# A change to a kernel

A Trainium2 kernel in raw Bass. Each change is traced through the code before it is run; then its result is given, and at the end why.

## The inputs

The reference program's inputs, by name, type and shape:

~~~text
x: float32 [625, 256]
src: int32 [10000]
dst: int32 [10000]
edge_type_16: int32 [10000]
edge_weight: float32 [10000]
edge_weight1: float32 [10000, 1]
node_vec: float32 [625]
L0_gnn_W0: float32 [512, 256]
L0_gnn_b0: float32 [256]
L0_gnn_W1: float32 [512, 256]
L0_gnn_b1: float32 [256]
L0_gnn_W2: float32 [512, 256]
L0_gnn_b2: float32 [256]
L0_gnn_Wf: float32 [1024, 256]
L0_gnn_bf: float32 [256]
L1_gnn_weight: float32 [16, 256, 256]
L1_gnn_gate_weight: float32 [16, 256, 1]
L2_gnn_Wp: float32 [128, 256]
L2_gnn_bp: float32 [128]
L2_gnn_W1: float32 [256, 128]
L2_gnn_b1: float32 [256]
L2_gnn_W2: float32 [256, 128]
L2_gnn_b2: float32 [256]
L3_gnn_gat_w: float32 [256, 256]
L3_gnn_gat_a_src: float32 [4, 64]
L3_gnn_gat_a_tgt: float32 [4, 64]
L3_gnn_gat_b: float32 [256]
L3_gnn_ln_local_g: float32 [256]
L3_gnn_ln_local_b: float32 [256]
L3_gnn_ln_global_g: float32 [256]
L3_gnn_ln_global_b: float32 [256]
L3_gnn_ln2_g: float32 [256]
L3_gnn_ln2_b: float32 [256]
L3_gnn_in_proj_w: float32 [512, 256]
L3_gnn_conv_w: float32 [256, 4]
L3_gnn_conv_b: float32 [256]
L3_gnn_x_proj_w: float32 [48, 256]
L3_gnn_dt_proj_w: float32 [256, 16]
L3_gnn_dt_proj_b: float32 [256]
L3_gnn_A_log: float32 [256, 16]
L3_gnn_D_param: float32 [256]
L3_gnn_out_proj_w: float32 [256, 256]
L3_gnn_wl: float32 [256, 256]
L3_gnn_wg: float32 [256, 256]
L3_gnn_ff1_w: float32 [512, 256]
L3_gnn_ff1_b: float32 [512]
L3_gnn_ff2_w: float32 [256, 512]
L3_gnn_ff2_b: float32 [256]
~~~

## The kernel

This version passes the check below. Parts that the changes do not touch are left out, as marked.

~~~python
from contextlib import ExitStack
import numpy as np
import concourse.bass as bass
from concourse import mybir
ALU = mybir.AluOpType
ACT = mybir.ActivationFunctionType
F32 = mybir.dt.float32
F16 = mybir.dt.float16
BF16 = mybir.dt.bfloat16
I32 = mybir.dt.int32
AX_X = mybir.AxisListType.X
ds = bass.ds
N = 625
T = 125
NT = N // T
E = 10000
ET = E // T
D = 256
C = D // 128
R = 16
Q = 128
NH, FH = 4, 64
NS = 16
RK = 16
DB = RK + 2 * NS
K4 = 4
EPS = 1e-5
BANK = 512
FAR = -1.0e30
PC = {}
# ... lines 31 to 35 left out
PCOLS = at
ROW = {name: i for i, name in enumerate(["bf", "b1", "b2", "a_src", "gat_b", "lnl_g", "lnl_b", "lng_g", "lng_b",
                                         "ln2_g", "ln2_b", "ff2_b"])}
NROW = len(ROW)
WSCALE = 256.0
GT = 4
GROUPS = ET // GT
LOW = NT // 2
UN = 4
RING = 2 * GT
EARLY = 3
X_ROWS = list(range(RK)) * 2 + list(range(RK, DB)) * 3
# ... lines 48 to 54 left out
def pieces(lo, hi):
    out = []
    while lo < hi:
        end = min(hi, (lo // BANK + 1) * BANK)
        out.append((lo, end))
        lo = end
    return out
def gnn_kernel(nc, x_in, edge_int, edge_flt, noise, pcols_in, rows_in, w0_in, w1_in, gw_in, w2_in, w3_in, xw_in, dtw_in,
               out, table):
    ctx = ExitStack()
    with ctx:
        def sb(name, shape, dt=F32):
            return ctx.enter_context(nc.sbuf_tensor(name, shape, dt))
        sems = {}
        def S(name):
            if name not in sems:
                sems[name] = ctx.enter_context(nc.semaphore(name))
            return sems[name]
        ident = sb("ident", [128, 128])
        ones = sb("ones", [128, 1])
        iota = sb("iota", [128, N], F16)
        pcol = sb("pcol", [128, 1])
        ncol = sb("ncol", [128, NT])
# ... lines 78 to 82 left out
        hn = sb("hn", [T, NT, D])
        CT = sb("CT", [T, NT, N])
# ... lines 85 to 100 left out
        half = sb("half", [128, 2])
        atgt = sb("atgt", [128, NH])
        gw_sb = sb("gw_sb", [128, C * R])
        zero = sb("zero", [128, T], F16)
        pick = sb("pick", [128, 2 * NS], BF16)
        span = sb("span", [ET, 2])
        spans = sb("spans", [1, 3, GROUPS])
# ... lines 108 to 110 left out
        PS = ctx.enter_context(nc.psum_tensor("PS", [128, 8 * BANK], F32))
        def a0(lo, n, rows_=128):
            return A0[0:rows_, lo:lo + n]
        def a1(lo, n, rows_=128):
            return A1[0:rows_, lo:lo + n]
        def cut(ap, k):
            return ap.rearrange("p (k n) -> p k n", k=k)
        ohd = A0[0:T, 0:ET * N // 2].bitcast(F16)
        wl0 = [a1(1024 * l, 1024).rearrange("p (k n) -> p k n", k=4) for l in range(3)]
        wf = a1(3072, 2048).rearrange("p (k n) -> p k n", k=8)
        hTs = [cut(a1(5120 + 1250 * l, 1250), C) for l in range(4)]
        g = cut(a1(10120, NT * D, T), NT)
        ohs = A1[0:T, 17025:17025 + RING * N // 2].bitcast(F16).rearrange("p (j n) -> p j n", j=RING)
        tmp = cut(a1(11400, 1250), C)
        idxf = a1(13900, ET, T)
        rcB = a1(12650, N)
        zB = a1(13275, N)
        CTn = cut(a1(13900, NT * N, T), NT)
# ... lines 129 to 135 left out
        GR = 40
        GG = 4
# ... lines 138 to 158 left out
        P = a0(0, 12500, T).rearrange("p (s h n) -> p s h n", s=NT, h=NH)
        V = a0(12500, 5000, T).rearrange("p (j h n) -> p j h n", j=2, h=NH)
# ... lines 161 to 163 left out
        projn = a1(0, NT * NH * 65, T).rearrange("p (s h f) -> p s h f", s=NT, h=NH)
        hl = cut(a1(3378, NT * D, T), NT)
        sa = cut(a1(5938, NT * D, T), NT)
        sb_ = cut(a1(7218, NT * D, T), NT)
        ha = cut(a1(8498, NT * D, T), NT)
        ssrc = small[:, 0:20].rearrange("p (s h) -> p s h", s=NT)
        mx = small[:, 20:25]
        m1 = small[:, 25:26]
        gm = small[:, 26:27]
        den = small[:, 30:50].rearrange("p (s h) -> p s h", s=NT)
        PT = A1[0:T, 7218:7218 + 1563].bitcast(F16)[:, 0:NT * N].rearrange("p (s n) -> p s n", s=NT)
        hn16 = A1[0:T, 8782:8782 + 1280].bitcast(F16).rearrange("p (k s n) -> p k s n", k=2, s=NT)
        xsT = hT
        xcp = cut(a1(18400, 1256), C)
        zT = cut(a0(23125, 1250), C)
        xc = cut(a0(12500, 1250), C)
        dbc = a0(13750, N)
        parts = A0[:, 24632:24632 + 313].bitcast(BF16)[:, 0:N]
        rest = a0(21875, N)
        xw = cut(a0(24375, C * 128), C)
        dt = cut(a0(14375, 1250), C)
        dtx = cut(a0(15625, 1250), C)
        dBx = cut(a0(16875, 1250), 2)
        hs = cut(a0(18125, 1250), 2)
        Cs = cut(a0(19375, 1250), 2)
# ... lines 189 to 201 left out
        def row(name):
            i = ROW[name]
            src = rows_early[:, i:i + 1, :] if i < EARLY else rows_late[:, i - EARLY:i - EARLY + 1, :]
            return src[0:T].to_broadcast([T, NT, D])
        def pc(name, c=0):
            return pcols[:, PC[name] + c:PC[name] + c + 1]
        def W(name, n):
            return w3[:, W3[name]:W3[name] + n]
        def nat(b, s):
            return PS[0:T, b * BANK + s * D:b * BANK + s * D + D]
        def nat_all(b):
            return PS[0:T, b * BANK:b * BANK + NT * D].rearrange("p (s n) -> p s n", s=NT)
        def adjacency(lo, hi):
            return PS[0:T, 128 * lo:128 * hi].rearrange("p (b n) -> p b n", n=128)[:, :, 0:T]
        def squares(flat, lo, hi):
            return flat[:, T * lo:T * hi].rearrange("p (b n) -> p b n", n=T)
        def tr(b, c, rows_=128):
            return PS[0:rows_, (b + 2 * c) * BANK:(b + 2 * c) * BANK + N]
        POOL_TILES, DVE_TILES, P_ORDER = (0, 3), (1, 2, 4), (1, 0, 2, 3, 4)
# ... lines 221 to 238 left out
            def store_rows(r, j):
                sp.wait_ge(S("y_act"), r + 1)
                sp.wait_ge(S("y_dve"), r + 1)
                sp.dma_start(table[ds(r, 1)].rearrange("r (p s) n -> p (r s) n", s=NT),
                             ystage[:, j % 2]).then_inc(S(f"y_stored{j % 2}"), 16)
# ... lines 244 to 263 left out
        def _(pool):
# ... lines 265 to 272 left out
            pool.wait_ge(S("idx_ready"), 1)
            pool.wait_ge(S("table_ready"), 1)
            for t in range(ET):
                if t >= GR:
                    pool.wait_ge(S("lo_ready"), t - GR + 1)
                pool.indirect_dma_start(gath[t % GR], None, table.rearrange("r n f -> (r n) f"),
                                        bass.IndirectOffsetOnAxis(idx[:, t:t + 1], 0)
                                        ).then_inc(S(f"gathered{t % GR // GG}"), 16)
            for s in POOL_TILES:
                pool.wait_ge(S(f"e_exp{s}"), 1)
                pool.tensor_tensor(P[:, s], P[:, s], CT[:, s:s + 1].to_broadcast([T, NH, N]), ALU.mult
                                   ).then_inc(S("p_pool"), 1)
            for n in range(NS):
                for c in range(C):
                    k = C * n + c
                    pool.wait_ge(S("scanned"), k + 1)
                    pool.wait_ge(S("C_ready"), n + 1)
                    if k >= 2:
                        pool.wait_ge(S("y_added"), k - 1)
                    pool.tensor_tensor(hc[:, c], hss[n % 2][:, c], Cs[:, n % 2], ALU.mult).then_inc(S("hc_ready"), 1)
        @block.scalar
        def _(act):
            count = [0]
            def link(ins):
                count[0] += 1
                ins.then_inc(S("act_chain"), 1)
                act.wait_ge(S("act_chain"), count[0])
            def norm_sqrt(k):
                act.wait_ge(S("var_ready"), k)
                act.activation(sd[:, :], ve[:, :], ACT.Sqrt).then_inc(S("std_ready"), 1)
# ... lines 303 to 315 left out
            def relu_transposed(k, dst):
                act.wait_ge(S("tr_done"), k)
                for c in range(C):
                    act.activation(dst[:, c], PS[:, 2 * c * BANK:2 * c * BANK + 640]
                                   .rearrange("p (s n) -> p s n", s=NT)[:, :, 0:T], ACT.Relu
                                   ).then_inc(S("hT_ready"), 1)
# ... lines 322 to 329 left out
            def high_weights(i, j):
                act.wait_ge(S(f"wr_in{j % 4}"), 16 * (i + j // 4 + 1))
                act.activation(w16[j % 4][:, 0], wring[:, j % 4], ACT.Copy, scale=WSCALE
                               ).then_inc(S("whigh_ready"), 1)
            def two_rows(i, j):
                act.wait_ge(S("y_mm"), i * 4 + j + 1)
                if j >= 2 or not isinstance(i, int) or i:
                    act.wait_ge(S(f"y_stored{j % 2}"), 16 * (i * 2 + j // 2))
                for s in range(2):
                    last = act.activation(ystage[:, j % 2, s], nat(3 * (j % 2), s), ACT.Copy,
                                          scale=gate[:, s, ds(i * 4 + j, 1)])
                last.then_inc(S("y_act"), 1)
# ... lines 342 to 390 left out
            def add_source(s):
                if s >= 2:
                    act.wait_ge(S("max_done"), s - 1)
                for h in range(NH):
                    last = act.activation(V[:, s % 2, h], stgt[:, h], ACT.Identity, bias=ssrc[:, s, h:h + 1])
                last.then_inc(S("v_ready"), 1)
# ... lines 397 to 409 left out
            for c in range(C):
                act.wait_ge(S("conv_done"), c + 1)
                act.activation(xc[:, c], xc[:, c], ACT.Silu, bias=pc("conv_b", c)).then_inc(S("xc_ready"), 1)
            act.wait_ge(S("dbc_mm"), 1)
            act.activation(dbc, PS[:, 5 * BANK:5 * BANK + N], ACT.Copy).then_inc(S("dbc_ready"), 1)
            act.activation(parts, PS[:, 5 * BANK:5 * BANK + N], ACT.Copy).then_inc(S("dbc_ready"), 1)
            act.activation(Aneg[:, :, :], pcols[:, PC["A_log"]:PC["A_log"] + C * NS]
                           .rearrange("p (c n) -> p c n", c=C), ACT.Exp).then_inc(S("A_exp"), 1)
            act.wait_ge(S("gm_ready"), 1)
            for s in (0, 1, 3, 2, 4):
                if s == 2:
                    act.wait_ge(S("sp_abs"), 1)
                    act.activation(hs, dBx, ACT.Exp, scale=-1.0).then_inc(S("sp_exp"), 1)
                act.activation(P[:, s], P[:, s], ACT.Exp, bias=gm).then_inc(S(f"e_exp{s}"), 1)
            act.wait_ge(S("sp_w"), 1)
            act.activation(Cs, hc, ACT.Ln).then_inc(S("sp_ln"), 1)
            act.wait_ge(S("attT_mm"), 1)
            act.activation(attT, PS[0:FH + 1, 0:NH * N], ACT.Copy).then_inc(S("attT_ready"), 1)
            act.wait_ge(S("elu_in"), 1)
            act.activation(sb_, sb_, ACT.Exp).then_inc(S("elu_exp"), 1)
            norm_sqrt(5)
            act.wait_ge(S("dt_ready"), 1)
            act.wait_ge(S("A_ready"), 1)
            for n in range(NS):
# ... lines 434 to 440 left out
                if n >= 2:
                    act.wait_ge(S("hc_ready"), C * (n - 1))
                act.activation(Cs[:, n % 2], tr(2, 0), ACT.Copy).then_inc(S("C_ready"), 1)
            act.wait_ge(S("yn_mm"), 1)
            act.activation(yn, nat_all(0), ACT.Copy).then_inc(S("yn_ready"), 1)
            norm_sqrt(6)
            for k, dst in ((5, hlT), (6, haT)):
                act.wait_ge(S("tr_done"), k)
                for c in range(C):
                    act.activation(dst[:, c], PS[:, 2 * c * BANK:2 * c * BANK + 640]
                                   .rearrange("p (s n) -> p s n", s=NT)[:, :, 0:T], ACT.Copy
                                   ).then_inc(S("hT_ready"), 1)
            act.wait_ge(S("g2_mm"), 1)
            act.activation(gt, nat_all(4), ACT.Sigmoid).then_inc(S("gt_ready"), 1)
# ... lines 455 to 464 left out
        def _(pe):
            mm = pe.matmul
            def transposes(src, k):
                for c in range(C):
                    for s in range(NT):
                        last = pe.transpose(PS[:, 2 * c * BANK + 128 * s:2 * c * BANK + 128 * s + T],
                                            src[:, s, 128 * c:128 * c + 128], ident[0:T, 0:T])
                last.then_inc(S("tr_done"), 1)
            def rows_product(bank, lT, r, first):
                for s in range(NT):
                    last = mm(nat(bank, s), lT[:, s * T:s * T + T], r, start=first and s % 2 == 0, stop=False,
                              skip_group_check=True)
                return last
            def wide(out_at, rows_, ops):
                for lo, hi in pieces(out_at, out_at + N):
                    for i, (l, r) in enumerate(ops):
                        last = mm(PS[0:rows_, lo:hi], l, r[:, lo - out_at:hi - out_at],
                                  start=i == 0, stop=i == len(ops) - 1)
                return last
# ... lines 484 to 496 left out
            def for_reached(i, u, add):
                if u == 0:
                    pe.load(reached_regs, reached[0:1, ds(i * UN, UN)])
                reached_reg = reached_regs[(NT + 2) * u:]
                for half_, tiles in enumerate((range(LOW), range(LOW, NT))):
                    with pe.If_ne(reached_reg[NT + half_], 0):
                        for d in tiles:
                            with pe.If_ne(reached_reg[d], 0):
                                add(d)
            def clear(banks, rows_):
                for b in banks:
                    mm(PS[0:T, b * BANK:(b + 1) * BANK], zero[0:T, :], iota[0:T, 0:BANK], start=True, stop=False,
                       skip_group_check=True)
            def close(at_):
                return mm(PS[0:T, at_:at_ + 16], zero[0:T, :], iota[0:T, 0:16], start=False, stop=False,
                          skip_group_check=True)
            def add_edges(i, u, sources):
                def add(d):
                    for j in range(GT):
                        onehot = ohd[:, ds(i * (UN * GT * N) + ((GT * u + j) * N + d * T), T)]
                        for s in range(NT):
                            at_ = d * 128 + s * 640
                            for src_ in sources[j]:
                                mm(PS[0:T, at_:at_ + T], src_[:, s * T:s * T + T], onehot, start=False,
                                   stop=False, skip_group_check=True)
                for_reached(i, u, add)
            pe.wait_ge(S("zero_ready"), 1)
            clear(range(7), T)
            pe.sem_inc(S("ohs_used"), RING)
            with pe.Fori(0, GROUPS // UN) as i:
                for u in range(UN):
                    pe.wait_ge(S("onehots"), 2 * GT * (i * UN + u + 1))
                    add_edges(i, u, [[ohs[:, (GT * u + j) % RING]] for j in range(GT)])
                    close(0).then_inc(S("ohs_used"), GT)
            close(0).then_inc(S("adjacency_done"), 1)
            pe.wait_ge(S("CT_act"), 1)
            pe.wait_ge(S("CT_dve"), 1)
            pe.wait_ge(S("ones_ready"), 1)
            wide(0, 128, [(ones[0:T, :].to_broadcast([T, 128]), CT[:, s]) for s in range(NT)]).then_inc(S("cnt_mm"), 1)
            pe.wait_ge(S("w0_in"), 16)
            pe.wait_ge(S("cnt_used"), 1)
            for l in range(3):
                h, w = hTs[l], wl0[l]
                if l:
                    pe.wait_ge(S("hT_ready"), 2 + C * l)
                for s in range(NT):
                    for c in range(C):
                        last = mm(nat(0, s), h[:, c, s * T:s * T + T], w[:, 2 + c], start=c == 0, stop=c == C - 1)
                last.then_inc(S("g_mm"), 1)
                pe.wait_ge(S("wd_ready"), l + 1)
                pe.wait_ge(S("g_ready"), l + 1)
                pe.wait_ge(S("CTn_ready"), 1)
                for m in range(C):
                    wide((3 + 2 * m) * BANK, 128,
                         [(w[:, c, 128 * m:128 * m + 128], h[:, c]) for c in range(C)] +
                         [(g[:, s, 128 * m:128 * m + 128], CTn[:, s]) for s in range(NT)]
                         ).then_inc(S("pre_mm"), 1)
            pe.wait_ge(S("hT_ready"), 8)
            for s in range(NT):
                for k in range(4 * C):
                    last = mm(nat(0, s), hTs[k // C][:, k % C, s * T:s * T + T], wf[:, k],
                              start=k == 0, stop=k == 4 * C - 1)
            last.then_inc(S("l0_mm_done"), 1)
            pe.wait_ge(S("hn_ready"), 2)
            transposes(hn, 2)
            pe.wait_ge(S("hT_ready"), 10)
            pe.wait_ge(S("params_in"), 64)
            def spread(c, s):
                return hT[:, c].rearrange("p (n s) -> p s n", s=NT)[:, s]
# ... lines 566 to 571 left out
            def relation(i, j, first):
                pe.wait_ge(S("wlow_ready"), i * 4 + j + 1)
                if not first:
                    pe.wait_ge(S("y_act"), i * 4 + j - 1)
                    pe.wait_ge(S("y_dve"), i * 4 + j - 1)
                parts_ = ((0, 0), (0, 1), (1, 0))
                for s in range(NT):
                    for c in range(C):
                        for k, (a, b) in enumerate(parts_):
                            last = mm(nat(3 * (j % 2), s), hT16[:, a, c, s], w16[j][:, b, c],
                                      start=c + k == 0, stop=c + k == C + 1)
                last.then_inc(S("y_mm"), 1)
# ... lines 584 to 587 left out
                    relation(i, j, False)
            pe.wait_ge(S("y_act"), R)
            pe.wait_ge(S("y_dve"), R)
            clear(range(7), T)
            pe.sem_inc(S("wohs_used"), RING)
            with pe.Fori(0, GROUPS // UN) as i:
                for u in range(UN):
                    pe.wait_ge(S("wonehots"), GT * (i * UN + u + 1))
                    add_edges(i, u, [[wohs[(GT * u + j) % RING][:, k] for k in range(2)] for j in range(GT)])
                    close(0).then_inc(S("wohs_used"), GT)
            close(0).then_inc(S("adjacency_done"), 1)
            pe.wait_ge(S("AwT_act"), 1)
            pe.wait_ge(S("AwT_dve"), 1)
            clear(range(3), T)
            pe.sem_inc(S("split_free"), RING)
            with pe.Fori(0, GROUPS // UN) as i:
                for u in range(UN):
                    pe.wait_ge(S("hi_ready"), GT * (i * UN + u + 1))
                    pe.wait_ge(S("lo_ready"), GT * (i * UN + u + 1))
                    def add(d):
                        for j in range(GT):
                            for k in range(2):
                                mm(PS[0:T, d * D:d * D + D],
                                   ohd[:, ds(i * (UN * GT * N) + ((GT * u + j) * N + d * T), T)],
                                   hilo[(GT * u + j) % RING][:, k], start=False, stop=False, skip_group_check=True)
                    for_reached(i, u, add)
                    close(0).then_inc(S("split_free"), GT)
            def along_columns(col):
                for s in range(NT):
                    last = pe.transpose(PS[0:T, 3 * BANK + s * 128:3 * BANK + s * 128 + T],
                                        col[:, s:s + 1].to_broadcast([T, T]), ident[0:T, 0:T])
                last.then_inc(S("keyB_mm"), 1)
# ... lines 620 to 671 left out
            for m in range(2 * C):
                last = wide(2 * m * BANK, 128, [(inw[:, c, 128 * m:128 * m + 128], xsT[:, c]) for c in range(C)])
            last.then_inc(S("in_mm"), 1)
            pe.wait_ge(S("mx_ready"), 1)
            pe.wait_ge(S("xcp_ready"), 2)
            pe.transpose(PS[0:T, 0:T], m1.to_broadcast([T, T]), ident[0:T, 0:T]).then_inc(S("mxT"), 1)
            pe.wait_ge(S("xc_ready"), 2)
            pe.wait_ge(S("zT_ready"), 2)
            pe.wait_ge(S("xw_in"), 16)
            wide(5 * BANK, 128, [(xw[:, c], xc[:, c]) for c in range(C)]).then_inc(S("dbc_mm"), 1)
            pe.wait_ge(S("dbc_ready"), 2)
            for m in range(C):
                last = wide(5 * BANK + N * m, 128, [(dtw[:, 128 * m:128 * m + 128], dbc[0:RK])])
            last.then_inc(S("dt_mm"), 1)
            started = set()
            for k, s in enumerate(P_ORDER):
                if s in POOL_TILES:
                    pe.wait_ge(S("p_pool"), POOL_TILES.index(s) + 1)
# ... lines 690 to 707 left out
            def add_states(n):
                for c in range(C):
                    pe.wait_ge(S("hc_ready"), C * n + c + 1)
                    for lo, hi in pieces(0, N):
                        last = mm(tr(4, c)[:, lo:hi], ident[:, :], hc[:, c, lo:hi],
                                  start=n == 0, stop=n == NS - 1, skip_group_check=True)
                    last.then_inc(S("y_added"), 1)
# ... lines 715 to 766 left out
        def _(dve):
            count = [0]
            def link(ins):
                count[0] += 1
                ins.then_inc(S("dve_chain"), 1)
                dve.wait_ge(S("dve_chain"), count[0])
            def norm(src, dst, k, g=None, b=None, middle=None):
                for s in range(NT):
                    last = dve.bn_stats(st[:, s], src[:, s])
                link(last)
                for s in range(NT):
                    last = dve.bn_aggr(mv[:, s], st[:, s])
                link(last)
                dve.tensor_scalar(ve[:, :], mv[:, :, 1], EPS, None, ALU.add).then_inc(S("var_ready"), 1)
                dve.wait_ge(S("std_ready"), k)
                link(dve.reciprocal(rstd[:, :], sd[:, :]))
                link(dve.tensor_tensor(sd[:, :], rstd[:, :], rstd[:, :], ALU.mult))
                link(dve.tensor_tensor(sd[:, :], sd[:, :], ve[:, :], ALU.mult))
                link(dve.tensor_scalar(sd[:, :], sd[:, :], -0.5, 1.5, ALU.mult, ALU.add))
                link(dve.tensor_tensor(rstd[:, :], rstd[:, :], sd[:, :], ALU.mult))
                for s in range(NT):
                    if g is None:
                        last = dve.tensor_scalar(dst[:, s], src[:, s], mv[:, s, 0:1], rstd[:, s:s + 1],
                                                 ALU.subtract, ALU.mult)
                    else:
                        last = dve.scalar_tensor_tensor(middle[:, s], src[:, s], mv[:, s, 0:1], g[:, s],
                                                        ALU.subtract, ALU.mult)
                if g is not None:
                    link(last)
                    for s in range(NT):
                        last = dve.scalar_tensor_tensor(dst[:, s], middle[:, s], rstd[:, s:s + 1], b[:, s],
                                                        ALU.mult, ALU.add)
                return last
# ... lines 800 to 826 left out
            with dve.Fori(0, ET // RING) as i:
                for j in range(RING):
# ... lines 829 to 832 left out
                    dve.tensor_scalar(ohs[:, j], iota[0:T, :], edgef[:, 0, ds(t, 1)], None, ALU.is_equal
                                      ).then_inc(S("onehots"), 1)
            dve.wait_ge(S("w0_in"), 16)
            for l in range(3):
                dve.tensor_tensor(wl0[l][:, 0:2], wl0[l][:, 0:2], wl0[l][:, 2:4], ALU.subtract
                                  ).then_inc(S("wd_ready"), 1)
            dve.wait_ge(S("adjacency_done"), 1)
            dve.tensor_copy(squares(CTf, 12, 25), adjacency(12, 25)).then_inc(S("CT_dve"), 1)
            dve.wait_ge(S("cnt_mm"), 1)
            link(dve.tensor_scalar(rcB, tr(0, 0), 1.0, None, ALU.max))
            dve.tensor_scalar(zB, tr(0, 0), 1.0, None, ALU.min).then_inc(S("cnt_used"), 1)
            link(dve.reciprocal(rcB, rcB))
            dve.wait_ge(S("CT_dve"), 1)
            dve.tensor_tensor(CTn, CT[:, :, :], A1[0:T, 12650:12650 + N].rearrange("p (s n) -> p s n", s=1)
                              .to_broadcast([T, NT, N]), ALU.mult).then_inc(S("CTn_ready"), 1)
            link(dve.tensor_reduce(deg[:, :], CT[:, :, :], AX_X, ALU.add))
            dve.wait_ge(S("params_in"), 64)
# ... lines 850 to 872 left out
            def low_weights(i, j):
                dve.wait_ge(S("whigh_ready"), i * 4 + j + 1)
                dve.scalar_tensor_tensor(w16[j % 4][:, 1], wring[:, j % 4], WSCALE, w16[j % 4][:, 0],
                                         ALU.mult, ALU.subtract).then_inc(S("wlow_ready"), 1)
            def three_rows(i, j):
                dve.wait_ge(S("y_mm"), i * 4 + j + 1)
                if j >= 2 or not isinstance(i, int) or i:
                    dve.wait_ge(S(f"y_stored{j % 2}"), 16 * (i * 2 + j // 2))
                dve.tensor_tensor(ystage[:, j % 2, 2:5], nat_all(3 * (j % 2))[:, 2:5],
                                  gate[:, 2:5, ds(i * 4 + j, 1)].to_broadcast([T, 3, D]), ALU.mult
                                  ).then_inc(S("y_dve"), 1)
# ... lines 884 to 940 left out
            last.then_inc(S("PT_ready"), 1)
            dve.tensor_scalar(far, CT[:, :, :], 0.0, FAR, ALU.is_equal, ALU.mult).then_inc(S("far_ready"), 1)
            dve.wait_ge(S("rows_late_in"), 16)
            dve.wait_ge(S("projn_ready"), 1)
            sa4 = sa.rearrange("p s (h f) -> p s h f", h=NH)
            asrc = row("a_src").rearrange("p s (h f) -> p s h f", h=NH)
            link(dve.tensor_tensor(sa4, projn[:, :, :, 0:FH], asrc, ALU.mult))
            dve.tensor_reduce(ssrc, sa4, AX_X, ALU.add).then_inc(S("ssrc_ready"), 1)
            dve.memset(xcp[:, :, 0:3], 0.0)
            dve.wait_ge(S("far_ready"), 1)
            for s in range(NT):
                dve.wait_ge(S("v_ready"), s + 1)
                link(dve.scalar_tensor_tensor(P[:, s], V[:, s % 2], 0.2, V[:, s % 2], ALU.mult, ALU.max))
                dve.tensor_tensor_reduce(out=P[:, s], in0=P[:, s],
                                         in1=far[:, s:s + 1].to_broadcast([T, NH, N]), scale=1.0, scalar=-3.0e38,
                                         op0=ALU.add, op1=ALU.max, accum_out=mx[:, s:s + 1]
                                         ).then_inc(S("max_done"), 1)
            dve.wait_ge(S("max_done"), NT)
            dve.tensor_reduce(m1, mx, AX_X, ALU.max).then_inc(S("mx_ready"), 1)
            for c in range(C):
                dve.wait_ge(S("xcp_ready"), c + 1)
                link(dve.tensor_scalar(xc[:, c], xcp[:, c, 0:N], pc("conv_w", K4 * c), None, ALU.mult))
                for k in range(1, K4):
                    last = dve.scalar_tensor_tensor(xc[:, c], xcp[:, c, k:k + N], pc("conv_w", K4 * c + k), xc[:, c],
                                                    ALU.mult, ALU.add)
                    if k < K4 - 1:
                        link(last)
                last.then_inc(S("conv_done"), 1)
                if c == 0:
                    dve.wait_ge(S("mxT"), 1)
                    link(dve.tensor_reduce(gm, PS[0:T, 0:T], AX_X, ALU.max))
                    dve.tensor_scalar(gm, gm, -1.0, None, ALU.mult).then_inc(S("gm_ready"), 1)
            dve.wait_ge(S("A_exp"), 1)
            dve.tensor_scalar(Aneg[:, :, :], Aneg[:, :, :], -1.0, None, ALU.mult).then_inc(S("A_ready"), 1)
            def times_edges(s):
                dve.wait_ge(S(f"e_exp{s}"), 1)
                dve.tensor_tensor(P[:, s], P[:, s], CT[:, s:s + 1].to_broadcast([T, NH, N]), ALU.mult
                                  ).then_inc(S("p_dve"), 1)
            times_edges(DVE_TILES[0])
            dve.wait_ge(S("dt_mm"), 1)
            for c in range(C):
                last = dve.tensor_scalar(dtx[:, c], PS[:, 5 * BANK + N * c:5 * BANK + N * c + N], pc("dt_b", c), None,
                                         ALU.add)
            last.then_inc(S("dt_read"), 1)
            dve.wait_ge(S("dt_read"), 1)
            dve.scalar_tensor_tensor(dBx, dtx, -1.0, dtx, ALU.mult, ALU.max).then_inc(S("sp_abs"), 1)
            link(dve.tensor_scalar(dt, dtx, 0.0, None, ALU.max))
            dve.wait_ge(S("dbc_ready"), 2)
            link(dve.tensor_tensor(rest, dbc, parts, ALU.subtract))
            link(dve.tensor_copy(parts[64:128], rest[64:128]))
# ... lines 991 to 994 left out
            dve.wait_ge(S("sp_exp"), 1)
            dve.tensor_scalar(hc, hs, 1.0, None, ALU.add).then_inc(S("sp_w"), 1)
            dve.wait_ge(S("sp_w"), 1)
            link(dve.scalar_tensor_tensor(dBx, hc, -1.0, hs, ALU.add, ALU.subtract))
# ... lines 999 to 1008 left out
            for s in range(NT):
                last = dve.tensor_tensor(sa4[:, s], att[:, s, :, 0:FH],
                                         den[:, s].rearrange("p (h f) -> p h f", f=1).to_broadcast([T, NH, FH]),
                                         ALU.mult)
            last.then_inc(S("att_used"), 1)
            dve.wait_ge(S("att_used"), 1)
            link(dve.tensor_tensor(sa, sa, hn[:, :, :], ALU.add))
            link(dve.tensor_tensor(sa, sa, row("gat_b"), ALU.add))
            dve.tensor_scalar(sb_, sa, 0.0, None, ALU.min).then_inc(S("elu_in"), 1)
            link(dve.tensor_scalar(sa, sa, 0.0, None, ALU.max))
            dve.wait_ge(S("elu_exp"), 1)
            link(dve.scalar_tensor_tensor(sa, sb_, -1.0, sa, ALU.add, ALU.add))
            norm(sa, hl, 5, row("lnl_g"), row("lnl_b"), hl).then_inc(S("hl_ready"), 1)
            dve.wait_ge(S("dt_ready"), 1)
            def inputs(n, c):
                dve.wait_ge(S("B_mm"), n + 1)
                if n >= 2:
                    dve.wait_ge(S("scanned"), C * (n - 2) + c + 1)
                dve.tensor_tensor(dBxs[n % 2][:, c], dtx[:, c], tr(0, 0), ALU.mult).then_inc(S("B_used"), 1)
            for c in range(C):
                inputs(0, c)
# ... lines 1030 to 1045 left out
            for c in range(C):
                dve.wait_ge(S("y_added"), C * (NS - 1) + c + 1)
                link(dve.scalar_tensor_tensor(xc[:, c], xc[:, c], pc("D", c), tr(4, c), ALU.mult, ALU.add))
                dve.tensor_tensor(xc[:, c], xc[:, c], zT[:, c], ALU.mult).then_inc(S("yT_ready"), 1)
            dve.wait_ge(S("back_mm"), 1)
            dve.tensor_tensor(sa, hn[:, :, :], nat_all(4), ALU.add).then_inc(S("back_used"), 1)
            dve.wait_ge(S("back_used"), 1)
            norm(sa, ha, 6, row("lng_g"), row("lng_b"), ha).then_inc(S("ha_ready"), 1)
            dve.wait_ge(S("ha_ready"), 1)
            link(dve.tensor_tensor(sa, hl, ha, ALU.subtract))
            link(dve.tensor_tensor(x[:, :, :], x[:, :, :], row("ln2_b"), ALU.add))
            dve.wait_ge(S("gt_ready"), 1)
            link(dve.tensor_tensor(sa, sa, gt, ALU.mult))
            dve.tensor_tensor(hf, sa, ha, ALU.add).then_inc(S("hf_ready"), 1)
            dve.wait_ge(S("hf_ready"), 1)
            link(dve.tensor_tensor(sa, hf, row("ff2_b"), ALU.add))
# ... lines 1062 to 1064 left out
def kernel(x, src, dst, edge_type_16, edge_weight, edge_weight1, node_vec, L1_gnn_weight, L1_gnn_gate_weight, **w):
# ... lines 1066 to 1068 left out
    def edges(a):
        return np.asarray(a).reshape(ET, T).T
    def chunks(a):
        a = np.asarray(a)
        return a.reshape(-1, 128, a.shape[1]).transpose(1, 0, 2).reshape(128, -1)
    def vec(name):
        return f[name].reshape(-1, 128).T
# ... lines 1076 to 1099 left out
    args = [nc.dram_tensor("in_" + name, a.shape, mybir.dt.from_np(a.dtype), kind="ExternalInput").ap()
            for name, a in arrays.items()]
    out = nc.dram_tensor("out_x", (N, D), F32, kind="ExternalOutput").ap()
    table = nc.dram_tensor("table", (R, N, D), F32, kind="Internal").ap()
# ... lines 1104 to 1106 left out
~~~

## The check

Each version is built for the chip and then run in the instruction-level simulator with its race detector on. The run must end, and the outputs must be finite and agree with the reference within bounds. A version can fail by a data race, a semaphore race, a deadlock, NaN or inf, wrong values, a read of memory that it has not written, or a refusal by the build. The simulator fills memory that was never written with NaN and refuses most reads of bytes that still belong to an earlier tile.

## Change 1, to the kernel above

~~~diff
--- before.py
+++ after.py
@@ -71,7 +71,7 @@
                 sems[name] = ctx.enter_context(nc.semaphore(name))
             return sems[name]
         ident = sb("ident", [128, 128])
-        ones = sb("ones", [128, 1])
+        ones = sb("ones", [128, 1], F16)
         iota = sb("iota", [128, N], F16)
         pcol = sb("pcol", [128, 1])
         ncol = sb("ncol", [128, NT])
@@ -101,7 +101,7 @@
         half = sb("half", [128, 2])
         atgt = sb("atgt", [128, NH])
         gw_sb = sb("gw_sb", [128, C * R])
-        zero = sb("zero", [128, T], F16)
+        zero = sb("zero", [128, 128], F16)
         pick = sb("pick", [128, 2 * NS], BF16)
         span = sb("span", [ET, 2])
         spans = sb("spans", [1, 3, GROUPS])
@@ -164,7 +164,7 @@
         projn = a1(0, NT * NH * 65, T).rearrange("p (s h f) -> p s h f", s=NT, h=NH)
         hl = cut(a1(3378, NT * D, T), NT)
         sa = cut(a1(5938, NT * D, T), NT)
-        sb_ = cut(a1(7218, NT * D, T), NT)
+        sb_ = hl
         ha = cut(a1(8498, NT * D, T), NT)
         ssrc = small[:, 0:20].rearrange("p (s h) -> p s h", s=NT)
         mx = small[:, 20:25]
@@ -176,13 +176,13 @@
         xsT = hT
         xcp = cut(a1(18400, 1256), C)
         zT = cut(a0(23125, 1250), C)
-        xc = cut(a0(12500, 1250), C)
-        dbc = a0(13750, N)
+        xc = cut(a1(7218, 1250), C)
+        dbc = a1(8498, N)
         parts = A0[:, 24632:24632 + 313].bitcast(BF16)[:, 0:N]
         rest = a0(21875, N)
         xw = cut(a0(24375, C * 128), C)
         dt = cut(a0(14375, 1250), C)
-        dtx = cut(a0(15625, 1250), C)
+        dtx = cut(a1(3378, 1250), C)
         dBx = cut(a0(16875, 1250), 2)
         hs = cut(a0(18125, 1250), 2)
         Cs = cut(a0(19375, 1250), 2)
@@ -282,6 +282,11 @@
                 pool.wait_ge(S(f"e_exp{s}"), 1)
                 pool.tensor_tensor(P[:, s], P[:, s], CT[:, s:s + 1].to_broadcast([T, NH, N]), ALU.mult
                                    ).then_inc(S("p_pool"), 1)
+            pool.wait_ge(S("att_used"), 1)
+            pool.tensor_tensor(sa, sa, hn[:, :, :], ALU.add).then_inc(S("sa_sum"), 1)
+            pool.wait_ge(S("rows_late_in"), 16)
+            pool.wait_ge(S("sa_sum"), 1)
+            pool.tensor_tensor(sa, sa, row("gat_b"), ALU.add).then_inc(S("sa_sum"), 1)
             for n in range(NS):
                 for c in range(C):
                     k = C * n + c
@@ -417,7 +422,7 @@
                            .rearrange("p (c n) -> p c n", c=C), ACT.Exp).then_inc(S("A_exp"), 1)
             act.wait_ge(S("gm_ready"), 1)
             for s in (0, 1, 3, 2, 4):
-                if s == 2:
+                if s == 1:
                     act.wait_ge(S("sp_abs"), 1)
                     act.activation(hs, dBx, ACT.Exp, scale=-1.0).then_inc(S("sp_exp"), 1)
                 act.activation(P[:, s], P[:, s], ACT.Exp, bias=gm).then_inc(S(f"e_exp{s}"), 1)
@@ -425,9 +430,6 @@
             act.activation(Cs, hc, ACT.Ln).then_inc(S("sp_ln"), 1)
             act.wait_ge(S("attT_mm"), 1)
             act.activation(attT, PS[0:FH + 1, 0:NH * N], ACT.Copy).then_inc(S("attT_ready"), 1)
-            act.wait_ge(S("elu_in"), 1)
-            act.activation(sb_, sb_, ACT.Exp).then_inc(S("elu_exp"), 1)
-            norm_sqrt(5)
             act.wait_ge(S("dt_ready"), 1)
             act.wait_ge(S("A_ready"), 1)
             for n in range(NS):
@@ -441,8 +443,11 @@
                 if n >= 2:
                     act.wait_ge(S("hc_ready"), C * (n - 1))
                 act.activation(Cs[:, n % 2], tr(2, 0), ACT.Copy).then_inc(S("C_ready"), 1)
+            act.wait_ge(S("elu_in"), 1)
+            act.activation(sb_, sb_, ACT.Exp).then_inc(S("elu_exp"), 1)
             act.wait_ge(S("yn_mm"), 1)
             act.activation(yn, nat_all(0), ACT.Copy).then_inc(S("yn_ready"), 1)
+            norm_sqrt(5)
             norm_sqrt(6)
             for k, dst in ((5, hlT), (6, haT)):
                 act.wait_ge(S("tr_done"), k)
@@ -503,14 +508,14 @@
                         for d in tiles:
                             with pe.If_ne(reached_reg[d], 0):
                                 add(d)
-            def clear(banks, rows_):
+            def clear(banks):
                 for b in banks:
-                    mm(PS[0:T, b * BANK:(b + 1) * BANK], zero[0:T, :], iota[0:T, 0:BANK], start=True, stop=False,
+                    mm(PS[:, b * BANK:(b + 1) * BANK], zero[0:T, :], iota[0:T, 0:BANK], start=True, stop=False,
                        skip_group_check=True)
             def close(at_):
-                return mm(PS[0:T, at_:at_ + 16], zero[0:T, :], iota[0:T, 0:16], start=False, stop=False,
+                return mm(PS[:, at_:at_ + 16], zero[0:T, :], iota[0:T, 0:16], start=False, stop=False,
                           skip_group_check=True)
-            def add_edges(i, u, sources):
+            def add_edges(i, u, sources, counted=False):
                 def add(d):
                     for j in range(GT):
                         onehot = ohd[:, ds(i * (UN * GT * N) + ((GT * u + j) * N + d * T), T)]
@@ -519,43 +524,53 @@
                             for src_ in sources[j]:
                                 mm(PS[0:T, at_:at_ + T], src_[:, s * T:s * T + T], onehot, start=False,
                                    stop=False, skip_group_check=True)
+                        if counted:
+                            mm(PS[:, (NT * NT + d) * 128:(NT * NT + d) * 128 + T], ones[0:T, :].to_broadcast([T, 128]), onehot,
+                               start=False, stop=False, skip_group_check=True)
                 for_reached(i, u, add)
             pe.wait_ge(S("zero_ready"), 1)
-            clear(range(7), T)
+            pe.wait_ge(S("ones_ready"), 1)
+            clear(range(8))
             pe.sem_inc(S("ohs_used"), RING)
             with pe.Fori(0, GROUPS // UN) as i:
                 for u in range(UN):
                     pe.wait_ge(S("onehots"), 2 * GT * (i * UN + u + 1))
-                    add_edges(i, u, [[ohs[:, (GT * u + j) % RING]] for j in range(GT)])
+                    add_edges(i, u, [[ohs[:, (GT * u + j) % RING]] for j in range(GT)], True)
                     close(0).then_inc(S("ohs_used"), GT)
             close(0).then_inc(S("adjacency_done"), 1)
+            pe.wait_ge(S("w0_in"), 16)
             pe.wait_ge(S("CT_act"), 1)
-            pe.wait_ge(S("CT_dve"), 1)
-            pe.wait_ge(S("ones_ready"), 1)
-            wide(0, 128, [(ones[0:T, :].to_broadcast([T, 128]), CT[:, s]) for s in range(NT)]).then_inc(S("cnt_mm"), 1)
-            pe.wait_ge(S("w0_in"), 16)
-            pe.wait_ge(S("cnt_used"), 1)
             for l in range(3):
                 h, w = hTs[l], wl0[l]
-                if l:
-                    pe.wait_ge(S("hT_ready"), 2 + C * l)
-                for s in range(NT):
-                    for c in range(C):
-                        last = mm(nat(0, s), h[:, c, s * T:s * T + T], w[:, 2 + c], start=c == 0, stop=c == C - 1)
+                for c in range(C):
+                    if l:
+                        pe.wait_ge(S("hT_ready"), C * l + c + 1)
+                    last = rows_product(0, h[:, c], w[:, 2 + c], c == 0)
                 last.then_inc(S("g_mm"), 1)
                 pe.wait_ge(S("wd_ready"), l + 1)
+                if l == 0:
+                    pe.wait_ge(S("CT_dve"), 1)
+                    pe.wait_ge(S("cnt_used"), 1)
+                def sums(m, ops, first):
+                    at_ = (3 + 2 * m) * BANK
+                    for lo, hi in pieces(at_, at_ + N):
+                        for i, (l_, r) in enumerate(ops):
+                            last = mm(PS[:, lo:hi], l_, r[:, lo - at_:hi - at_], start=first and i == 0, stop=False,
+                                      skip_group_check=True)
+                    return last
+                for m in range(C):
+                    sums(m, [(w[:, c, 128 * m:128 * m + 128], h[:, c]) for c in range(C)], True)
                 pe.wait_ge(S("g_ready"), l + 1)
                 pe.wait_ge(S("CTn_ready"), 1)
                 for m in range(C):
-                    wide((3 + 2 * m) * BANK, 128,
-                         [(w[:, c, 128 * m:128 * m + 128], h[:, c]) for c in range(C)] +
-                         [(g[:, s, 128 * m:128 * m + 128], CTn[:, s]) for s in range(NT)]
+                    sums(m, [(g[:, s, 128 * m:128 * m + 128], CTn[:, s]) for s in range(NT)], False
                          ).then_inc(S("pre_mm"), 1)
-            pe.wait_ge(S("hT_ready"), 8)
-            for s in range(NT):
-                for k in range(4 * C):
-                    last = mm(nat(0, s), hTs[k // C][:, k % C, s * T:s * T + T], wf[:, k],
-                              start=k == 0, stop=k == 4 * C - 1)
+            for k in range(4 * C):
+                if k == 3 * C:
+                    pe.wait_ge(S("hT_ready"), 7)
+                if k == 3 * C + 1:
+                    pe.wait_ge(S("hT_ready"), 8)
+                last = rows_product(0, hTs[k // C][:, k % C], wf[:, k], k == 0)
             last.then_inc(S("l0_mm_done"), 1)
             pe.wait_ge(S("hn_ready"), 2)
             transposes(hn, 2)
@@ -588,7 +603,7 @@
                     relation(i, j, False)
             pe.wait_ge(S("y_act"), R)
             pe.wait_ge(S("y_dve"), R)
-            clear(range(7), T)
+            clear(range(7))
             pe.sem_inc(S("wohs_used"), RING)
             with pe.Fori(0, GROUPS // UN) as i:
                 for u in range(UN):
@@ -598,7 +613,7 @@
             close(0).then_inc(S("adjacency_done"), 1)
             pe.wait_ge(S("AwT_act"), 1)
             pe.wait_ge(S("AwT_dve"), 1)
-            clear(range(3), T)
+            clear(range(3))
             pe.sem_inc(S("split_free"), RING)
             with pe.Fori(0, GROUPS // UN) as i:
                 for u in range(UN):
@@ -672,9 +687,6 @@
             for m in range(2 * C):
                 last = wide(2 * m * BANK, 128, [(inw[:, c, 128 * m:128 * m + 128], xsT[:, c]) for c in range(C)])
             last.then_inc(S("in_mm"), 1)
-            pe.wait_ge(S("mx_ready"), 1)
-            pe.wait_ge(S("xcp_ready"), 2)
-            pe.transpose(PS[0:T, 0:T], m1.to_broadcast([T, T]), ident[0:T, 0:T]).then_inc(S("mxT"), 1)
             pe.wait_ge(S("xc_ready"), 2)
             pe.wait_ge(S("zT_ready"), 2)
             pe.wait_ge(S("xw_in"), 16)
@@ -683,6 +695,8 @@
             for m in range(C):
                 last = wide(5 * BANK + N * m, 128, [(dtw[:, 128 * m:128 * m + 128], dbc[0:RK])])
             last.then_inc(S("dt_mm"), 1)
+            pe.wait_ge(S("mx_ready"), 1)
+            pe.transpose(PS[0:T, 0:T], m1.to_broadcast([T, T]), ident[0:T, 0:T]).then_inc(S("mxT"), 1)
             started = set()
             for k, s in enumerate(P_ORDER):
                 if s in POOL_TILES:
@@ -838,10 +852,11 @@
                                   ).then_inc(S("wd_ready"), 1)
             dve.wait_ge(S("adjacency_done"), 1)
             dve.tensor_copy(squares(CTf, 12, 25), adjacency(12, 25)).then_inc(S("CT_dve"), 1)
-            dve.wait_ge(S("cnt_mm"), 1)
-            link(dve.tensor_scalar(rcB, tr(0, 0), 1.0, None, ALU.max))
-            dve.tensor_scalar(zB, tr(0, 0), 1.0, None, ALU.min).then_inc(S("cnt_used"), 1)
+            cnt = PS[:, NT * NT * 128:(NT * NT + NT) * 128].rearrange("p (d n) -> p d n", d=NT)[:, :, 0:T]
+            link(dve.tensor_scalar(cut(rcB, NT), cnt, 1.0, None, ALU.max))
+            dve.tensor_scalar(cut(zB, NT), cnt, 1.0, None, ALU.min).then_inc(S("cnt_used"), 1)
             link(dve.reciprocal(rcB, rcB))
+            dve.wait_ge(S("CT_act"), 1)
             dve.wait_ge(S("CT_dve"), 1)
             dve.tensor_tensor(CTn, CT[:, :, :], A1[0:T, 12650:12650 + N].rearrange("p (s n) -> p s n", s=1)
                               .to_broadcast([T, NT, N]), ALU.mult).then_inc(S("CTn_ready"), 1)
@@ -947,8 +962,20 @@
             link(dve.tensor_tensor(sa4, projn[:, :, :, 0:FH], asrc, ALU.mult))
             dve.tensor_reduce(ssrc, sa4, AX_X, ALU.add).then_inc(S("ssrc_ready"), 1)
             dve.memset(xcp[:, :, 0:3], 0.0)
+            def convolve():
+                for c in range(C):
+                    dve.wait_ge(S("xcp_ready"), c + 1)
+                    link(dve.tensor_scalar(xc[:, c], xcp[:, c, 0:N], pc("conv_w", K4 * c), None, ALU.mult))
+                    for k in range(1, K4):
+                        last = dve.scalar_tensor_tensor(xc[:, c], xcp[:, c, k:k + N], pc("conv_w", K4 * c + k),
+                                                        xc[:, c], ALU.mult, ALU.add)
+                        if k < K4 - 1:
+                            link(last)
+                    last.then_inc(S("conv_done"), 1)
             dve.wait_ge(S("far_ready"), 1)
             for s in range(NT):
+                if s == 3:
+                    convolve()
                 dve.wait_ge(S("v_ready"), s + 1)
                 link(dve.scalar_tensor_tensor(P[:, s], V[:, s % 2], 0.2, V[:, s % 2], ALU.mult, ALU.max))
                 dve.tensor_tensor_reduce(out=P[:, s], in0=P[:, s],
@@ -957,34 +984,24 @@
                                          ).then_inc(S("max_done"), 1)
             dve.wait_ge(S("max_done"), NT)
             dve.tensor_reduce(m1, mx, AX_X, ALU.max).then_inc(S("mx_ready"), 1)
-            for c in range(C):
-                dve.wait_ge(S("xcp_ready"), c + 1)
-                link(dve.tensor_scalar(xc[:, c], xcp[:, c, 0:N], pc("conv_w", K4 * c), None, ALU.mult))
-                for k in range(1, K4):
-                    last = dve.scalar_tensor_tensor(xc[:, c], xcp[:, c, k:k + N], pc("conv_w", K4 * c + k), xc[:, c],
-                                                    ALU.mult, ALU.add)
-                    if k < K4 - 1:
-                        link(last)
-                last.then_inc(S("conv_done"), 1)
-                if c == 0:
-                    dve.wait_ge(S("mxT"), 1)
-                    link(dve.tensor_reduce(gm, PS[0:T, 0:T], AX_X, ALU.max))
-                    dve.tensor_scalar(gm, gm, -1.0, None, ALU.mult).then_inc(S("gm_ready"), 1)
+            dve.wait_ge(S("dt_mm"), 1)
+            for c in range(C):
+                last = dve.tensor_scalar(dtx[:, c], PS[:, 5 * BANK + N * c:5 * BANK + N * c + N], pc("dt_b", c), None,
+                                         ALU.add)
+            last.then_inc(S("dt_read"), 1)
+            dve.wait_ge(S("mxT"), 1)
+            link(dve.tensor_reduce(gm, PS[0:T, 0:T], AX_X, ALU.max))
+            dve.tensor_scalar(gm, gm, -1.0, None, ALU.mult).then_inc(S("gm_ready"), 1)
             dve.wait_ge(S("A_exp"), 1)
             dve.tensor_scalar(Aneg[:, :, :], Aneg[:, :, :], -1.0, None, ALU.mult).then_inc(S("A_ready"), 1)
+            dve.wait_ge(S("dt_read"), 1)
+            dve.scalar_tensor_tensor(dBx, dtx, -1.0, dtx, ALU.mult, ALU.max).then_inc(S("sp_abs"), 1)
+            link(dve.tensor_scalar(dt, dtx, 0.0, None, ALU.max))
             def times_edges(s):
                 dve.wait_ge(S(f"e_exp{s}"), 1)
                 dve.tensor_tensor(P[:, s], P[:, s], CT[:, s:s + 1].to_broadcast([T, NH, N]), ALU.mult
                                   ).then_inc(S("p_dve"), 1)
             times_edges(DVE_TILES[0])
-            dve.wait_ge(S("dt_mm"), 1)
-            for c in range(C):
-                last = dve.tensor_scalar(dtx[:, c], PS[:, 5 * BANK + N * c:5 * BANK + N * c + N], pc("dt_b", c), None,
-                                         ALU.add)
-            last.then_inc(S("dt_read"), 1)
-            dve.wait_ge(S("dt_read"), 1)
-            dve.scalar_tensor_tensor(dBx, dtx, -1.0, dtx, ALU.mult, ALU.max).then_inc(S("sp_abs"), 1)
-            link(dve.tensor_scalar(dt, dtx, 0.0, None, ALU.max))
             dve.wait_ge(S("dbc_ready"), 2)
             link(dve.tensor_tensor(rest, dbc, parts, ALU.subtract))
             link(dve.tensor_copy(parts[64:128], rest[64:128]))
@@ -1011,14 +1028,6 @@
                                          den[:, s].rearrange("p (h f) -> p h f", f=1).to_broadcast([T, NH, FH]),
                                          ALU.mult)
             last.then_inc(S("att_used"), 1)
-            dve.wait_ge(S("att_used"), 1)
-            link(dve.tensor_tensor(sa, sa, hn[:, :, :], ALU.add))
-            link(dve.tensor_tensor(sa, sa, row("gat_b"), ALU.add))
-            dve.tensor_scalar(sb_, sa, 0.0, None, ALU.min).then_inc(S("elu_in"), 1)
-            link(dve.tensor_scalar(sa, sa, 0.0, None, ALU.max))
-            dve.wait_ge(S("elu_exp"), 1)
-            link(dve.scalar_tensor_tensor(sa, sb_, -1.0, sa, ALU.add, ALU.add))
-            norm(sa, hl, 5, row("lnl_g"), row("lnl_b"), hl).then_inc(S("hl_ready"), 1)
             dve.wait_ge(S("dt_ready"), 1)
             def inputs(n, c):
                 dve.wait_ge(S("B_mm"), n + 1)
@@ -1047,6 +1056,12 @@
                 dve.wait_ge(S("y_added"), C * (NS - 1) + c + 1)
                 link(dve.scalar_tensor_tensor(xc[:, c], xc[:, c], pc("D", c), tr(4, c), ALU.mult, ALU.add))
                 dve.tensor_tensor(xc[:, c], xc[:, c], zT[:, c], ALU.mult).then_inc(S("yT_ready"), 1)
+            dve.wait_ge(S("sa_sum"), 2)
+            dve.tensor_scalar(sb_, sa, 0.0, None, ALU.min).then_inc(S("elu_in"), 1)
+            link(dve.tensor_scalar(sa, sa, 0.0, None, ALU.max))
+            dve.wait_ge(S("elu_exp"), 1)
+            link(dve.scalar_tensor_tensor(sa, sb_, -1.0, sa, ALU.add, ALU.add))
+            norm(sa, hl, 5, row("lnl_g"), row("lnl_b"), hl).then_inc(S("hl_ready"), 1)
             dve.wait_ge(S("back_mm"), 1)
             dve.tensor_tensor(sa, hn[:, :, :], nat_all(4), ALU.add).then_inc(S("back_used"), 1)
             dve.wait_ge(S("back_used"), 1)
~~~

### Trace

1. Inventory of the diff.
 - `ones` becomes F16; `zero` widens to [128, 128].
 - `sb_` becomes `hl` (A1 3378..4658). `xc` moves to A1 7218..8468, `dbc` to A1 8498..9123, `dtx` to A1 3378..4628.
 - Pool gains two additions on `sa` (waits `att_used`, `rows_late_in`; semaphore `sa_sum`).
 - ACT: `hs` Exp goes before e_exp1; the ELU Exp and `norm_sqrt(5)` go behind the scan.
 - PE: `clear` and `close` write 128 partitions; bank 7 is cleared; counts go to PSUM columns 3200..3840; `cnt_mm` is gone.
 - PE layers: `rows_product`, split `sums`, and finer `hT_ready` waits.
 - PE: the max transpose moves behind `dt_mm`.
 - DVE: counts read from PSUM, `convolve()` at s == 3, `dtx` before `gm`, ELU and norm 5 after the scan.

2. Count operands. `ones[0:T, :].to_broadcast([T, 128])` and `onehot` are both F16, with contraction T=125, M=128, N=125. d=0 writes 3200..3325, d=2 writes 3456..3581 in bank 6, d=3 starts at 3584 (bank 7), d=4 ends at 3837. No output crosses a bank. `clear(range(8))` covers both banks with `start=True`, so the later `start=False` products add onto zero. A skipped `If_ne` tile adds nothing to either the adjacency or the count. CT summed over sources equals the number of edges per destination, so the values agree. The last hidden question is whether another line uses `ones` with an fp32 partner; the only printed use was the removed `wide`, and the memset is left out.

3. Wider clear. `zero[0:T, :]` is now [125, 128] against `PS[:, ...]`, so M=128 matches. The memset behind `zero_ready` is not printed, nor are PE lines 484 to 496, which could use bank 7 before the clear. Neither can be settled here. `close(0)` adds zeros to columns 0..16, already written by a clear in all three uses.

4. Who still reads when PE starts layer 0? PE waits `CT_act`, then writes `nat(0, s)`, columns 0..1280, banks 0 to 2. DVE copies squares 12..25, columns 1536..3200, banks 3 to 6, then reads the counts in banks 6 and 7. Banks are disjoint. Before `sums` writes 1536..2161 and 2560..3185, PE waits `CT_dve` and `cnt_used`. The latter is on the second count read, and the first is linked. ACT's part of the copy is left out; DVE's half starting at square 12 leaves 0..12, exactly banks 0 to 2. DVE gained `wait_ge(S("CT_act"), 1)` before it reads all of CT, which replaces the order that `cnt_mm` carried.

5. Flags in `rows_product`. For c=0: s=0 starts bank 0, s=1 does not start and finds clear bits, s=2 starts bank 1, s=4 starts bank 2. For c=1 nothing starts and every element adds. The Trainium skill's PSUM page states that a clear bit means overwrite and a set bit means add, so the sum is right. For `wf`, k=0 starts and k=1..7 add.

6. Flags in `sums`. m=0 pieces are (1536, 2048) and (2048, 2161), m=1 pieces (2560, 3072) and (3072, 3185): four separate banks, each started once with i=0. The second call has `first=False`, and no start touches banks 3 to 6 between. Order between layers: l=1 waits `hT_ready` 3 then 4, l=2 waits 5 then 6, both before the next `sums` start. The last waits are 7 and 8. The first-layer wait is not needed more than before. One reservation: the lines raising `hT_ready` in the layers are left out; `relu_transposed` shows one increment per c in order on ACT. The `wf` product overwrites banks 0 to 2 after `g_ready` 3, so `g` has been evacuated.

7. DVE count shapes. `cnt` is [128, 5, 125], `cut(rcB, NT)` is [128, 5, 125]. The reciprocal follows a link. Closed.

8. `xc` against PT (7218..8781) and `dbc` against PT and hn16 (8782..10062). Could PE still read them? `convolve` waits `xcp_ready`, which rests on `in_mm`, whose operand `xsT` exists only after the sorting product. PT cannot be needed from the scan on either, since the old `sb_` overwrote 7218..8498 before the scan. `ha` at 8498..9778 is written after `back_mm`, when `dbc` is finished; `xc` ends at 8468, below it. `sa` ends at 7218. Hidden names in those columns cannot be excluded.

9. `dtx` against `sb_`/`hl`. `dtx` is last read by `inputs(15, c)` on DVE. `sb_` is written after the DVE waits for `y_added` up to 32, which follows the scan that consumed those inputs. The ELU result is consumed by a linked instruction before norm 5 writes `hl` as `middle`. No live overlap remains.

10. Cycle around `convolve`? DVE has done s=0,1,2, so `max_done` is 3. ACT's `add_source(4)` waits for `max_done` 3, and `add_source(3)` for 2. ACT can finish all five without DVE passing s=3, and can reach the xcp work too. V is no longer under `xc`, so an early write of `xc` does not spoil tile 3 or 4. PE gets `xc_ready` 2, which implies `xcp_ready` 2, replacing the removed wait.

11. Cycle around `gm`? DVE raises `mx_ready`, then waits `dt_mm`. PE needs `dbc_ready` 2 from ACT, which depends on `dbc_mm` only. ACT then raises `A_exp` and waits `gm_ready`. PE passes `mx_ready` and transposes into bank 0 while DVE reads banks 5 to 7. DVE gets `mxT`, raises `gm_ready`, then `sp_abs`, then calls `times_edges(1)`. ACT does tile 0, waits `sp_abs`, writes `hs`, does tile 1. DVE raises `sp_abs` before it waits e_exp1, so the chain moves. `dBx` (16875..18125) covers part of V, whose readers ended at `max_done` 5. `dt` (14375..15625) likewise.

12. Pool additions. `sa` is written by five DVE products with `att_used` on the last. Pool waits it, adds `hn`, waits `sa_sum` 1, adds `gat_b` (index 4, so `rows_late`, waited at 16), raises 2. All operands are SBUF. `att_used` needs only `p_pool`, already issued by Pool. DVE waits `sa_sum` 2 before reading `sa`.

13. Tail order. DVE raises `yT_ready`, then `elu_in`; ACT, past its scan loop, runs Exp, waits `yn_mm`, copies, then serves `norm_sqrt(5)`. DVE waits std_ready 5, which needs `yn_mm`, which needs only `yT_ready` if PE does not wait `hl_ready` first. PE lines 715 to 766 are left out. ACT copies `yn` from banks 0 to 2 before it reads transposes 5 from banks 0 to 3, so the `hl` transposes must come after `yn_mm`. Then `hl_ready` comes before DVE's `back_mm` wait, and `var_ready` 5 precedes 6. No cycle appears.

14. Weighing. No printed line yields a fault. The riskiest new access is the early write of `xc` at A1 7218, over PT; `dve.wait_ge(S("xcp_ready"), c + 1)` orders it behind the sorting product. The remaining doubt is in hidden lines: bank 7 before the first clear, other uses of `ones`, and hidden tenants of A1 3378..4628. The forecast is a pass, with a data race the likeliest failure.

Verdict before the run: it passes the check (chance of passing: 76 in 100).

### Result

The version passed the check.

## Why change 1 passed

A near version failed with a data race:

~~~text
RaceCondition: Single-core race (core 0)
READ(CT) without proper synchronization with prior op WRITE(CT) which is Activation instruction #4, but this READ is only synchronized with Activation instructions through #3.
Prior Instruction I-598 : ACT Activation wait:S[adjacency_done]>=1 out=[dt.float32@CT_set:[[3125, 125], [1, 1500]]] in=[dt.float32@PS_set:[[4096, 125], [128, 12], [1, 125]], 0, 1, 0] func=ActivationFunctionType.Copy  update:S[CT_act]++1
[cut]
~~~

From that version to this one:

~~~diff
--- before.py
+++ after.py
@@ -857,4 +857,5 @@
             dve.tensor_scalar(cut(zB, NT), cnt, 1.0, None, ALU.min).then_inc(S("cnt_used"), 1)
             link(dve.reciprocal(rcB, rcB))
+            dve.wait_ge(S("CT_act"), 1)
             dve.wait_ge(S("CT_dve"), 1)
             dve.tensor_tensor(CTn, CT[:, :, :], A1[0:T, 12650:12650 + N].rearrange("p (s n) -> p s n", s=1)
~~~

The easiest place to break is DVE's first full read of `CT`. Two engines fill it after `adjacency_done`: DVE copies squares 12..25 and raises `CT_dve`, while ACT copies the first 12 and raises `CT_act`. In the old kernel DVE waited for `cnt_mm`, and PE issued that product only after `CT_act` and `CT_dve`, so ACT's write was ordered through PE. The change counts edges in PSUM and deletes `cnt_mm`, and with it that order. PE still waits for `CT_act`, but before its `CTn` product DVE waits for nothing that PE signals after that wait. The new `dve.wait_ge(S("CT_act"), 1)` restores the order.

The near version differs by that one line. Its message names the READ of `CT` against I-598, the ACT copy of `[[3125, 125], [1, 1500]]` (12 squares of 125) that updates `S[CT_act]`. The printed part does not give the reader; it is likely the `CTn` product, the first DVE read of ACT's part after the missing wait.

The deciding rule comes from the code and the message: a reader must be ordered behind every engine's write of the bytes that it reads, directly or through another engine, as it was through PE in the old kernel. The Trainium skill's overview agrees that engines synchronise only through semaphores. The count reads need no `CT_act`: they use PSUM banks 6 and 7 after `adjacency_done`.

The trace in hindsight. The forecast was right. Step 4 decided it: it saw that `cnt_mm` had carried the order and that the `CT_act` wait on DVE replaces it. Step 14 nevertheless ranked the early write of `xc` as the riskiest access.
Step 12 is false in "`att_used` needs only `p_pool`": `P_ORDER` takes all five tiles, and 1, 2 and 4 are multiplied on DVE and counted on `p_dve`.
Steps 2, 3, 6, 8 and 13 lean on left-out lines: the memsets, bank 7 before the clear, the layers' `hT_ready` increments, the sorting product, and PE's tail. The pass settles these doubts for the simulator's check only; on a chip they are not run.

To carry over. When a change removes a product whose semaphore also carried a third engine's completion, list each engine that wrote the buffer and find the reader's remaining wait for each one.
